# A change to a kernel

A Trainium2 kernel in raw Bass. Each change is traced through the code before it is run; then its result is given, and at the end why.

## The kernel

This version passes the check below. Lines that stand in the diff are not repeated here, as marked.

~~~python
import concourse.bass as bass
from concourse import mybir
from contextlib import ExitStack
def stencil_adapter_kernel(nc, x, dt_b, expert_id, A_grid, B_grid, down_W, down_b, up_W, up_b,
                           expert_W, expert_b, domain_emb, ln_gamma, ln_beta, out):
    fp32, i32 = mybir.dt.float32, mybir.dt.int32
    ALU, ACT, AX = mybir.AluOpType, mybir.ActivationFunctionType, mybir.AxisListType
    NB, S, DD = x.shape
    A, E = down_b.shape[0], expert_b.shape[0]
    P = 128
# ... lines 11 to 16 stand in the diff
    V_UPB, V_DOWNB = ROWS, ROWS + CB
    GRAD = (3.0, -3.0, 1.0, 0.0)
    GRAD2 = (4.0, -6.0, 4.0, -1.0)
    EDGE = (-3.0, 4.0, -1.0)
    x_v = x.rearrange("b (p t) d -> b p (t d)", t=T)
    out_v = out.rearrange("b (p t) d -> b p (t d)", t=T)
    grid_v = [g.rearrange("c (p t) d -> c p t d", t=T) for g in (A_grid, B_grid)]
    comb_dram = nc.dram_tensor("comb_dram", [ROWS, P, DD + CB], fp32, kind="Internal").ap()
    ctx = ExitStack()
    with ctx:
        def sb(name, shape, dt=fp32):
            return ctx.enter_context(nc.sbuf_tensor(name, shape, dt))
        def pb(name, shape):
            return ctx.enter_context(nc.psum_tensor(name, shape, fp32))
        def sem(name):
            return ctx.enter_context(nc.semaphore(name))
        c_xp, c_xm, c_yp, c_ym, c_c, c_z = (sb(n, [P, T, DD]) for n in ("c_xp", "c_xm", "c_yp", "c_ym", "c_c", "c_z"))
        c_yghost = sb("c_yghost", [P, 2, T, 4])
# ... lines 35 to 41 stand in the diff
        vecT = sb("vecT", [P, P])
# ... lines 43 to 48 stand in the diff
        U, V, Yp, Ym, C = (sb(n, [P, 2, T, H]) for n in ("U", "V", "Yp", "Ym", "C"))
        Z = sb("Z", [P, T, DD])
        D = sb("D", [P, T, H])
        yg_part = sb("yg_part", [P, 2, T, 4])
        de_part = sb("de_part", [P, 2, T, 3])
        xT = sb("xT", [P, CB, S])
        xbT = sb("xbT", [P, CB, S])
        hT = sb("hT", [A, S])
        comb = sb("comb", [P, 2, DD + CB])
        total = sb("total", [P, 4, 2])
        neg_mean = sb("neg_mean", [P, 4, 2])
        squares = sb("squares", [P, 4, 2])
        spent = sb("spent", [P, 2, DD])
        var = sb("var", [P, 4, 2])
# ... lines 63 to 73 stand in the diff
        upN = U[:, 1, :, :].rearrange("p t h -> p (t h)")[:, 0:DD]
        vec_a = V[:, 0, 0, 0:P]
        vec_b = V[:, 1, 0, 0:P]
        expert = sb("expert", [A, 2, A])
# ... lines 78 to 91 stand in the diff
        comb_stored = [sem(f"comb_stored{k}") for k in range(2)]
        stored = [sem(f"stored{n}") for n in range(4)]
# ... lines 94 to 101 stand in the diff
            with eng.Fori(LEAD // 2, NB // 2 - 1) as i:
                body(i * 2, 0)
                body(i * 2 + 1, 1)
            body(NB - 2, 0), body(NB - 1, 1)
        def pair_of(b, k, h, back):
            q = b * 2 + (h - back)
            return (q, (2 * k + h - back) % 4) if known(q, 0) else None
# ... lines 109 to 127 stand in the diff
                sp.dma_start(expert[:, k, :], expert_W[i * 2 + k]).then_inc(expert_in[k], 16)
            def comb_stores(i, k):
                sp.wait_ge(s["comb_sb_ready"], i * 2 + (k + 1))
                sp.dma_start(comb_dram[i * 2 + k], comb[:, k, :]).then_inc(comb_stored[k], 16)
            for k in range(2):
                expert_loads(0, k)
            with sp.Fori(1, E // 2) as i:
                for k in range(2):
                    expert_loads(i, k)
                    comb_stores(i - 1, k)
            for k in range(2):
                comb_stores(E // 2 - 1, k)
            for k in range(2):
                comb_stores(E // 2, k)
            for k in range(2):
                sp.wait_ge(comb_stored[k], 16 * (E // 2 + 1))
            sp.wait_ge(s["rows_ready"], 1)
            def load_comb(b, k):
                e = sp.value_load(rows[0:1, bass.ds(b, 1)], min_val=0, max_val=ROWS - 1)
                sp.dma_start(comb[:, k, :], comb_dram[bass.ds(e, 1), :, :].rearrange("a p d -> p (a d)")).then_inc(comb_in[k], 16)
            load_comb(0, 0)
            def store_pair(q, slot):
                b2, th = q
                n = slot
                src = g[:, n, :, :].rearrange("p a d -> p (a d)")
                sp.dma_start(out_v[bass.ds(b2, 1), :, th * 2 * DD:(th + 1) * 2 * DD].rearrange("a p d -> p (a d)"),
                             src).then_inc(stored[n], 16)
            def body(b, k):
# ... lines 156 to 164 stand in the diff
                    for back, th in ((3, 1), (2, 0)):
                        if known(b, back):
                            sp.wait_ge(s["out_ready"], (b - back) * 2 + (th + 1))
                            store_pair((b - back, th), (2 * (k - back) + th) % 4)
            all_batches(sp, body)
            for q in range(2 * NB - 5, 2 * NB):
                sp.wait_ge(s["out_ready"], q + 1)
                store_pair((q // 2, q % 2), q % 4)
            for n in range(4):
                sp.wait_ge(stored[n], 16 * (NB // 2))
        @block.gpsimd
        def _(pool):
            pool.memset(wide[:, :], 0.0).then_inc(s["seeded"], 1)
            for tile, value in ((minus_half, -0.5), (one_over_d, 1.0 / DD), (eps, EPS)):
                pool.memset(tile[:, :], value).then_inc(s["seeded"], 1)
# ... lines 180 to 201 stand in the diff
                pool.wait_ge(s["var_done"], q + 1)
                pool.tensor_tensor(out=var_eps[:, n, :], in0=var[:, n, :], in1=eps[:, :], op=ALU.add).then_inc(s["ve_done"], 1)
                pool.wait_ge(s["ve_done"], q + 1)
                pool.tensor_tensor(out=rstd[:, n, :], in0=var_eps[:, n, :], in1=minus_half[:, :], op=ALU.pow).then_inc(s["rstd_ready"], 1)
            def body(b, k):
                for h in range(2):
                    products(b, k, h)
            all_batches(pool, body)
            for q in range(2 * NB - 5, 2 * NB):
                inverse_deviation(q, q % 4)
        @block.scalar
# ... lines 213 to 219 stand in the diff
            act.wait_ge(s["zeroed"], 3)
            act.dma_start(vec_a[0:E, :], expert_b).then_inc(s["vecs_in"], 16)
            act.dma_start(vec_b[0:E, :], domain_emb).then_inc(s["vecs_in"], 16)
            act.dma_start(vec_b[KEEP0:KEEP0 + 1, :], domain_emb[0:1, :]).then_inc(s["vecs_in"], 16)
# ... lines 224 to 253 stand in the diff
                act.activation(comb[:, k, DD:DD + CB], biasT[:, :, bass.ds(i * 2 + k, 1)].rearrange("p c a -> p (c a)"), ACT.Copy)
                act.activation(comb[:, k, 0:DD], src, ACT.Copy).then_inc(s["comb_sb_ready"], 1)
            def comb_row(i, k):
                act.wait_ge(s["comb_ps_ready"], i * 2 + (k + 1))
                comb_out(i, k, y_ps[2 + k][:, :])
            for k in range(2):
                comb_row(0, k)
            with act.Fori(1, E // 2) as i:
                for k in range(2):
                    comb_row(i, k)
            for k in range(2):
                comb_out(E // 2, k, upT[:, :])
            def statistics(q, n):
                if known(q):
                    act.wait_ge(s["squares_done"], q * 2)
                for j in range(2):
                    act.wait_ge(s["y_ready"], q * 2 + (j + 1))
                    act.activation(spent[:, j, :], y_ps[2 * (n % 2) + j][:, :], ACT.Identity,
                                   accum_out=total[:, n, j:j + 1]).then_inc(s["total_done"], 1)
                act.wait_ge(s["total_done"], q * 2 + 2)
                act.activation(neg_mean[:, n, :], total[:, n, :], ACT.Copy, scale=-1.0 / DD).then_inc(s["mean_done"], 1)
                act.wait_ge(s["mean_done"], q + 1)
                for j in range(2):
                    act.activation(spent[:, j, :], y_ps[2 * (n % 2) + j][:, :], ACT.Square, bias=neg_mean[:, n, j:j + 1],
# ... lines 278 to 283 stand in the diff
                    act.wait_ge(s["h_ready"], b + 0)
                    act.wait_ge(s["xb_ready"], b * CB)
                for c in range(CB):
# ... lines 287 to 295 stand in the diff
                act.wait_ge(s["x_taken"], b * CB + CB)
# ... lines 297 to 308 stand in the diff
            pe.wait_ge(s["wide_ready"], 1)
            pe.wait_ge(s["down_in"], 16)
            for c in range(CB):
                last = pe.transpose(x_ps[0][:, c * P:c * P + P], downN[:, c * P:c * P + P], ident)
            last.then_inc(s["weights_t"], 1)
            pe.wait_ge(s["up_in"], 16)
            for c in range(CB):
# ... lines 316 to 322 stand in the diff
                last = pe.matmul(y_ps[0][:, c * P:c * P + ROWS], upT[:, c * P:c * P + P], vecT[:, 0:ROWS], start=True, stop=True)
            last.then_inc(s["bias_ps"], 1)
            def comb_row(i, k):
                pe.wait_ge(expert_in[k], i * 16 + 16)
                if known(i):
                    pe.wait_ge(s["comb_sb_ready"], i * 2 + (k - 1))
                pe.matmul(y_ps[2 + k][:, :], expert[:, k, :], upT[:, :], start=True, stop=True).then_inc(s["comb_ps_ready"], 1)
            for k in range(2):
                comb_row(0, k)
            with pe.Fori(1, E // 2) as i:
                for k in range(2):
                    comb_row(i, k)
            def stencil(b, k, h):
                if h == 0:
                    pe.wait_ge(f_in[k], batch_loads(b, k))
# ... lines 338 to 346 stand in the diff
                    for t in range(T):
                        add(f[:, k, t, cols], t, start=(t == 0))
                    for t in range(T):
                        add(C[:, h, t, loc], t)
                    for t in range(T):
                        add(Yp[:, h, t, loc], t)
                    for t in range(T):
                        add(Ym[:, h, t, loc], t)
                    for t in range(T):
                        add(U[:, h, t, loc], (t - 1) % T, shift_up if t == 0 else None)
                    for t in range(T):
# ... lines 358 to 364 stand in the diff
                for t in (2 * th, 2 * th + 1):
                    if t == 0:
                        pe.wait_ge(s["hid_ready"], b + 1)
                        pe.wait_ge(comb_in[k], batch_combs(b, k))
                        pe.wait_ge(s["xb_ready"], b * CB + CB)
                    if known(b):
                        pe.wait_ge(s["g_done"], (b - 1) * T + (t + 1))
                    pe.matmul(y_ps[t][:, :], hT[:, t * P:t * P + P], comb[:, k, 0:DD], start=True, stop=False, skip_group_check=True)
                    for c in range(CB):
# ... lines 374 to 392 stand in the diff
        @block.vector
        def _(dve):
            dve.memset(vec_a, 0.0).then_inc(s["zeroed"], 1)
# ... lines 396 to 407 stand in the diff
            dve.wait_ge(s["idx_step"], 3)
            dve.tensor_tensor(out=idx_w[:, 3, :], in0=idx_w[:, 0, :], in1=idx_w[:, 1, :], op=ALU.add).then_inc(s["idx_step"], 1)
            dve.wait_ge(s["idx_step"], 4)
# ... lines 411 to 417 stand in the diff
                    r = j if side == 0 else 3 - j
                    col = j if side == 0 else DD - 4 + j
                    sign = 1.0 if side == 0 else -1.0
                    w = c_yghost[:, side, :, j]
                    dve.tensor_scalar(w, c_yp[:, :, col], 0.5 * GRAD2[r], None, ALU.mult).then_inc(s["edge_ready"], 1)
                    n_edge += 1
                    if GRAD[r]:
                        dve.wait_ge(s["edge_ready"], n_edge)
# ... lines 426 to 463 stand in the diff
                                                  op0=ALU.mult, op1=ALU.mult))
                    step(dve.scalar_tensor_tensor(out=rb0[:, r, :], in0=rb0[:, r, :], scalar=w_grad2[:, r:r + 1], in1=rf[:, r, :],
# ... lines 466 to 478 stand in the diff
                    step(dve.tensor_scalar(e, z[:, col:col + 1], -sign * EDGE[0], None, ALU.mult))
                    settle()
                    for jj, wgt in ((j1, EDGE[1]), (j2, EDGE[2])):
# ... lines 482 to 488 stand in the diff
                dve.wait_ge(s["u_ready"], b + 1)
                if known(b):
                    dve.wait_ge(s["x_ready"], (b - 1) * CB + (2 * h + 2))
                z0, z1 = (0, H + 1) if h == 0 else (H + 1, DD)
                dve.tensor_tensor(out=Z[:, :, z0:z1], in0=u[:, k, :, z0:z1], in1=c_z[:, :, z0:z1], op=ALU.mult).then_inc(s["z_done"], 1)
# ... lines 494 to 500 stand in the diff
                else:
                    dve.tensor_tensor(out=D[:, :, 0:H - 1], in0=Z[:, :, H + 1:DD], in1=Z[:, :, H - 1:DD - 2], op=ALU.subtract).then_inc(s["d_done"], 1)
                dve.wait_ge(s["edge_parts"], n + 1)
# ... lines 504 to 515 stand in the diff
                for j in range(2):
                    dve.wait_ge(s["squares_done"], q * 2 + (j + 1))
                    dve.scalar_tensor_tensor(out=g[:, n, j, :], in0=y_ps[2 * (n % 2) + j][:, :], scalar=neg_mean[:, n, j:j + 1],
                                             in1=gamma[:, :], op0=ALU.add, op1=ALU.mult).then_inc(s["g_done"], 1)
            def finish(q, n):
                dve.wait_ge(s["rstd_ready"], q + 1)
                dve.wait_ge(s["g_done"], q * 2 + 2)
                for j in range(2):
                    last = dve.scalar_tensor_tensor(out=g[:, n, j, :], in0=g[:, n, j, :], scalar=rstd[:, n, j:j + 1], in1=beta[:, :],
                                                    op0=ALU.mult, op1=ALU.add)
                last.then_inc(s["out_ready"], 1)
            def norm_slot(b, k, h):
                for back, what in ((4, centre), (5, finish)):
                    q = pair_of(b, k, h, back)
                    if q:
                        what(*q)
            def body(b, k):
                for h in range(2):
                    row_terms(b, k, h)
                    if isinstance(b, int) and (b, h) == (0, 0):
                        row_ghosts()
                    norm_slot(b, k, h)
            dve.wait_ge(s["weights_t"], 2)
            all_batches(dve, body)
            for m in range(5):
                q = 2 * NB - 4 + m
                if q < 2 * NB:
                    centre(q, q % 4)
                finish(q - 1, (q - 1) % 4)
_INS = ['x', 'condB_dt', 'itok_B_0_15', 'L0_cond_A_grid', 'L0_cond_B_grid', 'L1_cond_down_W', 'L1_cond_down_b',
        'L1_cond_up_W', 'L1_cond_up_b', 'L1_cond_expert_W', 'L1_cond_expert_b', 'L1_cond_domain_emb',
        'L1_cond_ln_gamma', 'L1_cond_ln_beta']
def kernel(**inputs):
    import numpy as _np
    import concourse.bacc as _bacc
    from concourse import mybir as _mybir
    from concourse.bass_utils import run_bass_kernel_spmd as _run
    nc = _bacc.Bacc("TRN2", target_bir_lowering=False, num_devices=1)
    arrays, args = {}, []
    for name in _INS:
        a = _np.ascontiguousarray(inputs[name])
        arrays[f"in_{name}_dram"] = a
        args.append(nc.dram_tensor(f"in_{name}_dram", a.shape, _mybir.dt.from_np(a.dtype), kind="ExternalInput").ap())
    args.append(nc.dram_tensor("out_0_dram", inputs["x"].shape, _mybir.dt.float32, kind="ExternalOutput").ap())
    stencil_adapter_kernel(nc, *args)
    r = _run(nc, [arrays], core_ids=[0])
    return r.results[0]["out_0_dram"]
~~~

## The check

Each version is built for the chip and then run in the instruction-level simulator with its race detector on. The run must end, and the outputs must be finite and agree with the reference within bounds. A version can fail by a data race, a semaphore race, a deadlock, NaN or inf, wrong values, a read of memory that it has not written, or a refusal by the build. The simulator fills memory that was never written with NaN and refuses most reads of bytes that still belong to an earlier tile.

## Change 1, to the kernel above

~~~diff
--- before.py
+++ after.py
@@ -11,6 +11,7 @@
     T = S // P
     CB = DD // P
     H = DD // 2
+    EDGE_OPS = 20
     LEAD = 4
     EPS = 1e-5
     KEEP0, KEEPN, ROWS = E, E + 1, E + 2
@@ -35,7 +36,7 @@
         c_dedge = sb("c_dedge", [P, 2, T, 3])
         wide = sb("wide", [P, P + 4])
         ident, shift_up, shift_down = wide[:, 2:P + 2], wide[:, 3:P + 3], wide[:, 1:P + 1]
-        dts = sb("dts", [P, NB])
+        dts = sb("dts", [P, 2])
         gamma, beta = sb("gamma", [P, DD]), sb("beta", [P, DD])
         downT = sb("downT", [P, CB, A])
         upT = sb("upT", [A, DD])
@@ -43,6 +44,7 @@
         biasT = sb("biasT", [P, CB, ROWS])
         rows = sb("rows", [1, NB], i32)
         ghosts = sb("ghosts", [P, DD])
+        picks = sb("picks", [P, 2 * NB])
         minus_half, one_over_d, eps = (sb(n, [P, 2]) for n in ("minus_half", "one_over_d", "eps"))
         f = sb("f", [P, 2, T, DD])
         u = sb("u", [P, 2, T, DD])
@@ -63,11 +65,10 @@
         var_eps = sb("var_eps", [P, 4, 2])
         rstd = sb("rstd", [P, 4, 2])
         g = sb("g", [P, 4, 2, DD])
-        rf = sb("rf", [2 * NB, T, DD])
-        rb2 = sb("rb2", [2 * NB, T, DD])
-        ra0, rb0 = xT[0:2 * NB, :, :], xbT[0:2 * NB, :, :]
-        w_grad, w_grad2, w_z = (sb(n, [2 * NB, 4]) for n in ("w_grad", "w_grad2", "w_z"))
-        dt2 = sb("dt2", [2 * NB, 1])
+        rf, rb2 = (sb(n, [P, 2, DD]) for n in ("rf", "rb2"))
+        ra0, rb0 = xT[:, 0:2, :], xbT[:, 0:2, :]
+        w_grad, w_grad2, w_z = (sb(n, [P, 2]) for n in ("w_grad", "w_grad2", "w_z"))
+        dt2 = sb("dt2", [P, 1])
         halfX, halfY = g[:, 0:2, :, :], g[:, 2:4, :, :]
         flat = lambda v: v.rearrange("p a b d -> p (a b d)")
         downN = U[:, 0, :, :].rearrange("p t h -> p (t h)")[:, 0:DD]
@@ -78,14 +79,15 @@
         idx_i = sb("idx_i", [1, NB], i32)
         idx_w = sb("idx_w", [1, 4, NB])
         x_ps = [pb(f"x_ps{n}", [P, S]) for n in range(2)]
-        h_ps = pb("h_ps", [A, S])
+        u_ps = pb("u_ps", [P, T, H])
         y_ps = [pb(f"y_ps{n}", [P, DD]) for n in range(T)]
-        names = ("grid_in small_in border_in vecs_in zeroed seeded wide_ready down_in up_in "
-                 "half_ready coef_ready edge_ready weights_t weights_ready vec_sum vec_t vec_ready bias_ps bias_ready "
+        names = ("small_in border_in vecs_in zeroed seeded wide_ready down_in up_in "
+                 "half_ready sum_ready c_ready z_ready coef_ready edge_ready weights_t weights_ready vec_sum vec_t vec_ready bias_ps bias_ready "
                  "comb_ps_ready comb_sb_ready border_step ghosts_ready idx_step rows_ready "
-                 "u_ready z_done d_done xp_done edge_parts edges_done xm_done uv_done y_done "
+                 "picks_ready u_ready u_ps_ready z_done d_done xp_done edge_parts edges_done xm_done uv_done y_done "
                  "x_ready x_taken xb_ready h_ready hid_ready y_ready total_done mean_done squares_done g_done var_done ve_done rstd_ready out_ready")
         s = {n: sem(n) for n in names.split()}
+        grid_in = {n: sem(f"grid_in_{n}") for n in ("A0", "B0", "A1", "B1", "B2")}
         f_in = [sem(f"f_in{k}") for k in range(2)]
         comb_in = [sem(f"comb_in{k}") for k in range(2)]
         expert_in = [sem(f"expert_in{k}") for k in range(2)]
@@ -94,8 +96,9 @@
         def known(n, least=1):
             return not isinstance(n, int) or n >= least
         def batch_loads(b, k):
+            return (b - k) * 16 + 32
+        def batch_combs(b, k):
             return (b - k) * 8 + 16
-        batch_combs = batch_loads
         def all_batches(eng, body):
             for b in range(LEAD):
                 body(b, b % 2)
@@ -109,19 +112,24 @@
         block = ctx.enter_context(nc.Block())
         @block.sync
         def _(sp):
-            sp.dma_start(c_ym[:, :, :], grid_v[0][1]).then_inc(s["grid_in"], 16)
-            sp.dma_start(c_yp[:, :, :], grid_v[1][1]).then_inc(s["grid_in"], 16)
-            sp.dma_start(c_xp[:, :, :], grid_v[1][0]).then_inc(s["grid_in"], 16)
-            sp.dma_start(c_xm[:, :, :], grid_v[0][0]).then_inc(s["grid_in"], 16)
-            sp.dma_start(c_z[:, :, :], grid_v[1][2]).then_inc(s["grid_in"], 16)
+            sp.dma_start(c_xp[:, :, :], grid_v[1][0]).then_inc(grid_in["B0"], 16)
+            sp.dma_start(c_xm[:, :, :], grid_v[0][0]).then_inc(grid_in["A0"], 16)
+            sp.dma_start(c_yp[:, :, :], grid_v[1][1]).then_inc(grid_in["B1"], 16)
+            sp.dma_start(c_ym[:, :, :], grid_v[0][1]).then_inc(grid_in["A1"], 16)
             sp.dma_start(f[:, 0, :, :], x_v[0]).then_inc(f_in[0], 16)
+            sp.dma_start(dts[:, 0:1], dt_b[0:1].partition_broadcast(P)).then_inc(f_in[0], 16)
+            sp.dma_start(c_z[:, :, :], grid_v[1][2]).then_inc(grid_in["B2"], 16)
+            for m in range(2):
+                for side in range(2):
+                    r0 = 2 * m + (0, S - 4)[side]
+                    p0 = 2 * NB * m + NB * side
+                    p1 = p0 + NB
+                    sp.dma_start(rf[p0:p1, :, :], x[:, r0:r0 + 2, :]).then_inc(s["border_in"], 16)
+                    sp.dma_start(dt2[p0:p1, :], dt_b.rearrange("(b a) -> b a", a=1)).then_inc(s["border_in"], 16)
+                    for dst, src in ((ra0[p0:p1], A_grid[0]), (rb0[p0:p1], B_grid[0]), (rb2[p0:p1, :, :], B_grid[2])):
+                        sp.dma_start(dst, src[r0:r0 + 2, :].partition_broadcast(NB)).then_inc(s["border_in"], 16)
             sp.dma_start(f[:, 1, :, :], x_v[1]).then_inc(f_in[1], 16)
-            for side, r0 in ((0, 0), (1, S - 4)):
-                p0, p1 = side * NB, (side + 1) * NB
-                sp.dma_start(rf[p0:p1, :, :], x[:, r0:r0 + 4, :]).then_inc(s["border_in"], 16)
-                sp.dma_start(dt2[p0:p1, :], dt_b.rearrange("(b a) -> b a", a=1)).then_inc(s["border_in"], 16)
-                for dst, src in ((ra0[p0:p1], A_grid[0]), (rb0[p0:p1], B_grid[0]), (rb2[p0:p1, :, :], B_grid[2])):
-                    sp.dma_start(dst, src[r0:r0 + 4, :].partition_broadcast(NB)).then_inc(s["border_in"], 16)
+            sp.dma_start(dts[:, 1:2], dt_b[1:2].partition_broadcast(P)).then_inc(f_in[1], 16)
             def expert_loads(i, k):
                 if known(i):
                     sp.wait_ge(s["comb_ps_ready"], i * 2 + (k - 1))
@@ -156,9 +164,11 @@
                 last = isinstance(b, int) and b == NB - 1
                 if not last:
                     if known(b):
+                        following = b + 1 if isinstance(b, int) else sp.snap(b + 1)
                         sp.wait_ge(s["x_ready"], b * CB)
-                        sp.dma_start(f[:, 1 - k, :, :], x_v[bass.ds(b + 1, 1), :, :].rearrange("a p d -> p (a d)")
+                        sp.dma_start(f[:, 1 - k, :, :], x_v[bass.ds(following, 1), :, :].rearrange("a p d -> p (a d)")
                                      ).then_inc(f_in[1 - k], 16)
+                        sp.dma_start(dts[:, 1 - k:2 - k], dt_b[bass.ds(following, 1)].partition_broadcast(P)).then_inc(f_in[1 - k], 16)
                         sp.wait_ge(s["y_ready"], b * T)
                     load_comb(b + 1, 1 - k)
                 if known(b, 2):
@@ -180,22 +190,28 @@
             pool.wait_ge(s["seeded"], 1)
             pool.affine_select(out=wide[:, :], in_=wide[:, :], compare_op=ALU.not_equal, fill=1.0,
                                base=2, pattern=[[-1, P + 4]], channel_multiplier=1).then_inc(s["wide_ready"], 1)
-            pool.wait_ge(s["coef_ready"], 6)
+            pool.wait_ge(s["half_ready"], 2)
+            pool.tensor_tensor(out=c_c[:, :, :], in0=halfX.rearrange("p a b d -> p (a b) d"), in1=halfY.rearrange("p a b d -> p (a b) d"),
+                               op=ALU.add).then_inc(s["sum_ready"], 1)
+            pool.wait_ge(s["coef_ready"], 4)
             pool.wait_ge(s["vec_t"], 1)
             def products(b, k, h):
                 J = slice(H * h, H * h + H)
                 pool.wait_ge(s["u_ready"], b + 1)
                 if known(b):
                     pool.wait_ge(s["x_ready"], (b - 1) * CB + (2 * h + 2))
-                pool.tensor_tensor(out=V[:, h, :, :], in0=u[:, k, :, J], in1=c_xm[:, :, J], op=ALU.mult).then_inc(s["xm_done"], 1)
+                a, lo, n = (1, 0, H - 1) if h == 0 else (0, H - 1, H)
+                pool.tensor_tensor(out=Ym[:, h, :, a:a + n], in0=u[:, k, :, lo:lo + n], in1=c_ym[:, :, lo:lo + n], op=ALU.mult)
                 q = pair_of(b, k, h, 5)
                 if q:
                     inverse_deviation(*q)
-                a, lo, n = (1, 0, H - 1) if h == 0 else (0, H - 1, H)
-                pool.tensor_tensor(out=Ym[:, h, :, a:a + n], in0=u[:, k, :, lo:lo + n], in1=c_ym[:, :, lo:lo + n], op=ALU.mult)
                 lo, n = (1, H) if h == 0 else (H + 1, H - 1)
-                pool.tensor_tensor(out=Yp[:, h, :, 0:n], in0=u[:, k, :, lo:lo + n], in1=c_yp[:, :, lo:lo + n], op=ALU.mult)
-                pool.tensor_tensor(out=C[:, h, :, :], in0=u[:, k, :, J], in1=c_c[:, :, J], op=ALU.mult).then_inc(s["y_done"], 1)
+                last = pool.tensor_tensor(out=Yp[:, h, :, 0:n], in0=u[:, k, :, lo:lo + n], in1=c_yp[:, :, lo:lo + n], op=ALU.mult)
+                if h == 0:
+                    if isinstance(b, int) and b == 0:
+                        pool.wait_ge(s["c_ready"], 1)
+                    last = pool.tensor_tensor(out=C[:, h, :, :], in0=u[:, k, :, J], in1=c_c[:, :, J], op=ALU.mult)
+                last.then_inc(s["y_done"], 1)
             def inverse_deviation(q, n):
                 pool.wait_ge(s["squares_done"], q * 2 + 2)
                 pool.tensor_tensor(out=var[:, n, :], in0=squares[:, n, :], in1=one_over_d[:, :], op=ALU.mult).then_inc(s["var_done"], 1)
@@ -213,7 +229,6 @@
         def _(act):
             act.dma_start(downN, down_W).then_inc(s["down_in"], 16)
             act.dma_start(upN.rearrange("p (c a) -> p c a", c=CB), up_W.rearrange("(c p) a -> p c a", p=P)).then_inc(s["up_in"], 16)
-            act.dma_start(dts[:, :], dt_b.partition_broadcast(P)).then_inc(s["small_in"], 16)
             act.dma_start(idx_i[:, :], expert_id.rearrange("(a b) -> a b", a=1)).then_inc(s["small_in"], 16)
             act.dma_start(gamma[:, :], ln_gamma.partition_broadcast(P)).then_inc(s["small_in"], 16)
             act.dma_start(beta[:, :], ln_beta.partition_broadcast(P)).then_inc(s["small_in"], 16)
@@ -224,30 +239,40 @@
             act.dma_start(vec_b[KEEPN:KEEPN + 1, :], domain_emb[E - 1:E, :]).then_inc(s["vecs_in"], 16)
             act.dma_start(vec_b[V_UPB:V_UPB + CB, :], up_b.rearrange("(c p) -> c p", p=P)).then_inc(s["vecs_in"], 16)
             act.dma_start(vec_b[V_DOWNB:V_DOWNB + 1, :], down_b.rearrange("(a p) -> a p", a=1)).then_inc(s["vecs_in"], 16)
-            act.wait_ge(s["grid_in"], 80)
+            act.wait_ge(grid_in["B0"], 16)
+            act.activation(flat(halfX), c_xp[:, :, :].rearrange("p t d -> p (t d)"), ACT.Copy, scale=0.5).then_inc(s["half_ready"], 1)
+            act.wait_ge(grid_in["B1"], 16)
             act.activation(flat(halfY), c_yp[:, :, :].rearrange("p t d -> p (t d)"), ACT.Copy, scale=0.5).then_inc(s["half_ready"], 1)
-            act.activation(flat(halfX), c_xp[:, :, :].rearrange("p t d -> p (t d)"), ACT.Copy, scale=0.5).then_inc(s["half_ready"], 1)
             def scale_by_dt(b, k):
                 act.wait_ge(f_in[k], batch_loads(b, k))
                 if known(b, 2):
                     act.wait_ge(s["uv_done"], (b - 1) * 2)
                     act.wait_ge(s["y_done"], (b - 1) * 2)
                 act.activation(u[:, k, :, :].rearrange("p t d -> p (t d)"), f[:, k, :, :].rearrange("p t d -> p (t d)"),
-                               ACT.Copy, scale=dts[:, bass.ds(b, 1)]).then_inc(s["u_ready"], 1)
+                               ACT.Copy, scale=dts[:, k:k + 1]).then_inc(s["u_ready"], 1)
+            def scale_half(b, k, h):
+                if known(b) or h:
+                    act.wait_ge(s["uv_done"], b * 2 + h)
+                act.activation(u_ps[:, :, :], f[:, k, :, H * h:H * h + H], ACT.Copy,
+                               scale=dts[:, k:k + 1]).then_inc(s["u_ps_ready"], 1)
+            scale_by_dt(0, 0)
+            scale_half(0, 0, 0)
+            act.wait_ge(s["edge_ready"], EDGE_OPS)
+            act.activation(c_z[:, :, :].rearrange("p t d -> p (t d)"), c_z[:, :, :].rearrange("p t d -> p (t d)"), ACT.Copy, scale=0.25).then_inc(s["z_ready"], 1)
+            act.wait_ge(s["sum_ready"], 1)
+            act.activation(c_c[:, :, :].rearrange("p t d -> p (t d)"), c_c[:, :, :].rearrange("p t d -> p (t d)"), ACT.Copy, scale=-2.0).then_inc(s["c_ready"], 1)
             act.wait_ge(s["weights_t"], 1)
             act.activation(downT[:, :, :].rearrange("p c a -> p (c a)"), x_ps[0][:, :], ACT.Copy).then_inc(s["weights_ready"], 1)
             act.wait_ge(s["weights_t"], 2)
             act.activation(upT[:, :], x_ps[1][:, :], ACT.Copy).then_inc(s["weights_ready"], 1)
             act.wait_ge(s["vec_t"], 1)
-            act.activation(vecT[:, :], h_ps[:, 0:P], ACT.Copy).then_inc(s["vec_ready"], 1)
+            act.activation(vecT[:, :], y_ps[1][:, 0:P], ACT.Copy).then_inc(s["vec_ready"], 1)
             act.wait_ge(s["vec_ready"], 1)
             act.wait_ge(s["bias_ps"], 1)
             for c in range(CB):
                 act.activation(biasT[:, c, :], y_ps[0][:, c * P:c * P + ROWS], ACT.Identity,
                                bias=vecT[:, V_UPB + c:V_UPB + c + 1]).then_inc(s["bias_ready"], 1)
             act.wait_ge(s["bias_ready"], CB)
-            act.wait_ge(s["small_in"], 64)
-            scale_by_dt(0, 0)
             def comb_out(i, k, src):
                 if known(i):
                     act.wait_ge(comb_stored[k], i * 16)
@@ -278,6 +303,9 @@
                                    accum_out=squares[:, n, j:j + 1]).then_inc(s["squares_done"], 1)
             def body(b, k):
                 last = isinstance(b, int) and b == NB - 1
+                scale_half(b, k, 1)
+                if known(b, 2):
+                    statistics((b - 2) * 2 + 1, (2 * k + 1) % 4)
                 if not last:
                     scale_by_dt(b + 1, 1 - k)
                 if known(b):
@@ -287,9 +315,12 @@
                     act.wait_ge(s["x_ready"], b * CB + (c + 1))
                     if isinstance(b, int) and b == 0 and c == 0:
                         act.wait_ge(s["ghosts_ready"], 1)
-                    act.activation(xT[:, c, :], x_ps[c % 2][:, :], ACT.Relu).then_inc(s["x_taken"], 1)
-                    if c == 1 and known(b):
-                        statistics((b - 1) * 2, (2 * (k - 1)) % 4)
+                    act.activation(xT[:, c, :], x_ps[(c + k) % 2][:, :], ACT.Relu).then_inc(s["x_taken"], 1)
+                    if c == 1:
+                        if known(b):
+                            statistics((b - 1) * 2, (2 * (k - 1)) % 4)
+                        if not last:
+                            scale_half(b + 1, 1 - k, 0)
                 act.wait_ge(comb_in[k], batch_combs(b, k))
                 if known(b):
                     act.wait_ge(s["y_ready"], b * T)
@@ -297,12 +328,10 @@
                 for c in range(CB):
                     act.activation(xbT[:, c, :], xT[:, c, :], ACT.Identity,
                                    bias=comb[:, k, DD + c:DD + c + 1]).then_inc(s["xb_ready"], 1)
-                if known(b):
-                    statistics((b - 1) * 2 + 1, (2 * (k - 1) + 1) % 4)
                 act.wait_ge(s["h_ready"], b + 1)
-                act.activation(hT[:, :], h_ps[:, :], ACT.Gelu, bias=vecT[:, V_DOWNB:V_DOWNB + 1]).then_inc(s["hid_ready"], 1)
+                act.activation(hT[:, :], x_ps[(CB + k) % 2][:, :], ACT.Gelu, bias=vecT[:, V_DOWNB:V_DOWNB + 1]).then_inc(s["hid_ready"], 1)
             all_batches(act, body)
-            for q in range(2 * NB - 2, 2 * NB):
+            for q in range(2 * NB - 3, 2 * NB):
                 statistics(q, q % 4)
         @block.tensor
         def _(pe):
@@ -316,7 +345,7 @@
                 last = pe.transpose(x_ps[1][:, c * P:c * P + P], upN[:, c * P:c * P + P], ident)
             last.then_inc(s["weights_t"], 1)
             pe.wait_ge(s["vec_sum"], 1)
-            pe.transpose(h_ps[:, 0:P], vec_a, ident).then_inc(s["vec_t"], 1)
+            pe.transpose(y_ps[1][:, 0:P], vec_a, ident).then_inc(s["vec_t"], 1)
             pe.wait_ge(s["weights_ready"], 2)
             pe.wait_ge(s["vec_ready"], 1)
             for c in range(CB):
@@ -338,9 +367,11 @@
                 pe.wait_ge(s["y_done"], b * 2 + (h + 1))
                 pe.wait_ge(s["uv_done"], b * 2 + (h + 1))
                 for c in (2 * h, 2 * h + 1):
-                    if known(b) or c >= 2:
+                    if c >= 2:
                         pe.wait_ge(s["x_taken"], b * CB + (c - 1))
-                    bank, cols, loc = x_ps[c % 2], slice(c * P, c * P + P), slice((c % 2) * P, (c % 2) * P + P)
+                    elif known(b):
+                        pe.wait_ge(*((s["x_taken"], b * CB), (s["hid_ready"], b + 0))[c])
+                    bank, cols, loc = x_ps[(c + k) % 2], slice(c * P, c * P + P), slice((c % 2) * P, (c % 2) * P + P)
                     def add(term, t_out, shift=None, start=False):
                         pe.matmul(bank[:, t_out * P:t_out * P + P], term, ident if shift is None else shift, start=start, stop=False,
                                   is_transpose=(shift is None), skip_group_check=True)
@@ -358,7 +389,7 @@
                         add(V[:, h, t, loc], (t + 1) % T, shift_down if t == T - 1 else None)
                     if isinstance(b, int) and b == 0 and c == 0:
                         pe.wait_ge(s["ghosts_ready"], 1)
-                    pick = wide[:, 2:P + 2].rearrange("p (s b) -> p b s", b=NB)[:, bass.ds(b, 1), 0:2].rearrange("p a s -> p (a s)")
+                    pick = picks[:, :].rearrange("p (s b) -> p b s", b=NB)[:, bass.ds(b, 1), :].rearrange("p a s -> p (a s)")
                     pe.matmul(bank[:, 0:S:S - 1], ghosts[:, cols], pick, start=False, stop=True,
                               skip_group_check=True).then_inc(s["x_ready"], 1)
             def up(b, k, th):
@@ -374,19 +405,17 @@
                         last = pe.matmul(y_ps[t][:, c * P:c * P + P], xbT[:, c, t * P:t * P + P], ident, start=False,
                                          stop=(c == CB - 1), is_transpose=True, skip_group_check=True)
                     last.then_inc(s["y_ready"], 1)
-            def down(b):
+            def down(b, k):
                 pe.wait_ge(s["x_taken"], b * CB + CB)
-                if known(b):
-                    pe.wait_ge(s["hid_ready"], b + 0)
                 for c in range(CB):
-                    last = pe.matmul(h_ps[:, :], downT[:, c, :], xT[:, c, :], start=(c == 0), stop=(c == CB - 1))
+                    last = pe.matmul(x_ps[(CB + k) % 2][:, :], downT[:, c, :], xT[:, c, :], start=(c == 0), stop=(c == CB - 1))
                 last.then_inc(s["h_ready"], 1)
             def body(b, k):
                 for h in range(2):
                     stencil(b, k, h)
                     if known(b):
                         up(b - 1, 1 - k, h)
-                down(b)
+                down(b, k)
             all_batches(pe, body)
             for th in range(2):
                 up(NB - 1, 1, th)
@@ -396,12 +425,15 @@
             dve.memset(vec_b, 0.0).then_inc(s["zeroed"], 1)
             dve.memset(ghosts[:, :], 0.0).then_inc(s["zeroed"], 1)
             for r in range(4):
+                p0, col = 2 * NB * (r // 2), slice(r % 2, r % 2 + 1)
                 for w, first, last, scale in ((w_grad, GRAD[r], -GRAD[3 - r], 0.5), (w_grad2, GRAD2[r], GRAD2[3 - r], 0.5),
                                               (w_z, GRAD[r], -GRAD[3 - r], 0.25)):
-                    dve.memset(w[0:NB, r:r + 1], first * scale)
-                    dve.memset(w[NB:2 * NB, r:r + 1], last * scale).then_inc(s["border_step"], 1)
+                    dve.memset(w[p0:p0 + NB, col], first * scale)
+                    dve.memset(w[p0 + NB:p0 + 2 * NB, col], last * scale).then_inc(s["border_step"], 1)
             n_border = [12]
-            dve.wait_ge(s["small_in"], 64)
+            dve.wait_ge(s["wide_ready"], 1)
+            dve.tensor_tensor(out=picks[:, :], in0=ident[:, 0:2 * NB], in1=ident[:, 2 * NB:4 * NB], op=ALU.add).then_inc(s["picks_ready"], 1)
+            dve.wait_ge(s["small_in"], 48)
             dve.tensor_scalar(idx_w[:, 0, :], idx_i[:, :], 0.0, float(E - 1), ALU.max, ALU.min).then_inc(s["idx_step"], 1)
             dve.tensor_scalar(idx_w[:, 1, :], idx_i[:, :], 0.0, float(KEEP0), ALU.is_lt, ALU.mult).then_inc(s["idx_step"], 1)
             dve.tensor_scalar(idx_w[:, 2, :], idx_i[:, :], float(E - 1), float(KEEPN - (E - 1)), ALU.is_gt, ALU.mult).then_inc(s["idx_step"], 1)
@@ -411,7 +443,18 @@
             dve.tensor_tensor(out=rows[:, :], in0=idx_w[:, 3, :], in1=idx_w[:, 2, :], op=ALU.add).then_inc(s["rows_ready"], 1)
             dve.wait_ge(s["vecs_in"], 96)
             dve.tensor_tensor(out=vec_a, in0=vec_a, in1=vec_b, op=ALU.add).then_inc(s["vec_sum"], 1)
-            dve.wait_ge(s["grid_in"], 80)
+            def grids(plus, minus, half, n):
+                hv = half.rearrange("p a b d -> p (a b) d")
+                dve.wait_ge(s["half_ready"], n + 1)
+                dve.scalar_tensor_tensor(out=plus[:, :, :], in0=minus[:, :, :], scalar=-0.5, in1=hv,
+                                         op0=ALU.mult, op1=ALU.add).then_inc(s["coef_ready"], 1)
+                dve.wait_ge(s["coef_ready"], 1 + 2 * n)
+                dve.scalar_tensor_tensor(out=minus[:, :, :], in0=minus[:, :, :], scalar=0.5, in1=hv,
+                                         op0=ALU.mult, op1=ALU.add).then_inc(s["coef_ready"], 1)
+            dve.wait_ge(grid_in["A0"], 16)
+            grids(c_xp, c_xm, halfX, 0)
+            dve.wait_ge(grid_in["A1"], 16)
+            dve.wait_ge(grid_in["B1"], 16)
             n_edge = 0
             for side in range(2):
                 for j in range(4):
@@ -426,38 +469,31 @@
                         dve.scalar_tensor_tensor(out=w, in0=c_ym[:, :, col], scalar=0.5 * sign * GRAD[r], in1=w,
                                                  op0=ALU.mult, op1=ALU.add).then_inc(s["edge_ready"], 1)
                         n_edge += 1
+            dve.wait_ge(s["edge_ready"], n_edge)
+            grids(c_yp, c_ym, halfY, 1)
+            dve.wait_ge(grid_in["B2"], 16)
+            for side in range(2):
                 for j in range(3):
                     r = j if side == 0 else 2 - j
                     col = j if side == 0 else DD - 3 + j
                     sign = 1.0 if side == 0 else -1.0
                     dve.tensor_scalar(c_dedge[:, side, :, j], c_z[:, :, col], 0.25 * sign * EDGE[r], None, ALU.mult).then_inc(s["edge_ready"], 1)
                     n_edge += 1
-            dve.wait_ge(s["edge_ready"], n_edge)
-            dve.scalar_tensor_tensor(out=c_c[:, :, :], in0=c_xp[:, :, :], scalar=-1.0, in1=c_yp[:, :, :],
-                                     op0=ALU.mult, op1=ALU.subtract).then_inc(s["coef_ready"], 1)
-            dve.tensor_scalar(c_z[:, :, :], c_z[:, :, :], 0.25, None, ALU.mult).then_inc(s["coef_ready"], 1)
-            dve.wait_ge(s["coef_ready"], 2)
-            for n, (plus, minus, half) in enumerate(((c_yp, c_ym, halfY), (c_xp, c_xm, halfX))):
-                dve.wait_ge(s["half_ready"], n + 1)
-                hv = half.rearrange("p a b d -> p (a b) d")
-                dve.scalar_tensor_tensor(out=plus[:, :, :], in0=minus[:, :, :], scalar=-0.5, in1=hv,
-                                         op0=ALU.mult, op1=ALU.add).then_inc(s["coef_ready"], 1)
-                dve.wait_ge(s["coef_ready"], 3 + 2 * n)
-                dve.scalar_tensor_tensor(out=minus[:, :, :], in0=minus[:, :, :], scalar=0.5, in1=hv,
-                                         op0=ALU.mult, op1=ALU.add).then_inc(s["coef_ready"], 1)
-            dve.wait_ge(s["coef_ready"], 6)
+            assert n_edge == EDGE_OPS
+            dve.wait_ge(s["edge_ready"], EDGE_OPS)
+            dve.wait_ge(s["coef_ready"], 4)
+            dve.wait_ge(s["z_ready"], 1)
             def row_ghosts():
-                R = 2 * NB
                 def step(ins):
                     ins.then_inc(s["border_step"], 1)
                     n_border[0] += 1
                 def settle():
                     dve.wait_ge(s["border_step"], n_border[0])
-                dve.wait_ge(s["border_in"], 160)
+                dve.wait_ge(s["border_in"], 20 * 16)
                 settle()
                 step(dve.tensor_scalar(rf[:, :, :], rf[:, :, :], dt2[:, :], None, ALU.mult))
                 settle()
-                for r in range(4):
+                for r in range(2):
                     step(dve.scalar_tensor_tensor(out=rb2[:, r, :], in0=rb2[:, r, :], scalar=w_z[:, r:r + 1], in1=rf[:, r, :],
                                                   op0=ALU.mult, op1=ALU.mult))
                     step(dve.scalar_tensor_tensor(out=ra0[:, r, :], in0=ra0[:, r, :], scalar=w_grad[:, r:r + 1], in1=rf[:, r, :],
@@ -466,13 +502,10 @@
                                                   op0=ALU.mult, op1=ALU.mult))
                 settle()
                 step(dve.tensor_tensor(out=ra0[:, :, :], in0=ra0[:, :, :], in1=rb0[:, :, :], op=ALU.add))
-                step(dve.tensor_tensor(out=rb2[:, 0:2, :], in0=rb2[:, 0:2, :], in1=rb2[:, 2:4, :], op=ALU.add))
-                settle()
-                step(dve.tensor_tensor(out=ra0[:, 0:2, :], in0=ra0[:, 0:2, :], in1=ra0[:, 2:4, :], op=ALU.add))
                 step(dve.tensor_tensor(out=rb2[:, 0, :], in0=rb2[:, 0, :], in1=rb2[:, 1, :], op=ALU.add))
                 settle()
                 step(dve.tensor_tensor(out=ra0[:, 0, :], in0=ra0[:, 0, :], in1=ra0[:, 1, :], op=ALU.add))
-                z, d = rb2[:, 0, :], rb2[:, 2, :]
+                z, d = rb2[:, 0, :], rb2[:, 1, :]
                 step(dve.tensor_tensor(out=d[:, 1:DD - 1], in0=z[:, 0:DD - 2], in1=z[:, 2:DD], op=ALU.subtract))
                 for col, j1, j2, sign in ((0, 1, 2, 1.0), (DD - 1, DD - 2, DD - 3, -1.0)):
                     e = d[:, col:col + 1]
@@ -482,7 +515,7 @@
                         step(dve.scalar_tensor_tensor(out=e, in0=z[:, jj:jj + 1], scalar=-sign * wgt, in1=e, op0=ALU.mult, op1=ALU.add))
                         settle()
                 dve.wait_ge(s["zeroed"], 3)
-                dve.tensor_tensor(out=ghosts[0:R, :], in0=ra0[:, 0, :], in1=d, op=ALU.add).then_inc(s["ghosts_ready"], 1)
+                dve.tensor_tensor(out=ghosts[:, :], in0=ra0[:, 0, :], in1=d, op=ALU.add).then_inc(s["ghosts_ready"], 1)
             def row_terms(b, k, h):
                 n = b * 2 + h
                 J = slice(H * h, H * h + H)
@@ -494,7 +527,6 @@
                 e4, e3 = ((0, 4), (0, 3)) if h == 0 else ((DD - 4, DD), (DD - 3, DD))
                 dve.tensor_tensor(out=yg_part[:, h, :, :], in0=u[:, k, :, e4[0]:e4[1]], in1=c_yghost[:, h, :, :], op=ALU.mult)
                 dve.tensor_tensor(out=de_part[:, h, :, :], in0=u[:, k, :, e3[0]:e3[1]], in1=c_dedge[:, h, :, :], op=ALU.mult).then_inc(s["edge_parts"], 1)
-                dve.tensor_tensor(out=U[:, h, :, :], in0=u[:, k, :, J], in1=c_xp[:, :, J], op=ALU.mult).then_inc(s["xp_done"], 1)
                 dve.wait_ge(s["z_done"], n + 1)
                 if h == 0:
                     dve.tensor_tensor(out=D[:, :, 1:H], in0=Z[:, :, 2:H + 1], in1=Z[:, :, 0:H - 1], op=ALU.subtract).then_inc(s["d_done"], 1)
@@ -504,12 +536,19 @@
                 ghost, edge = (Ym[:, h, :, 0:1], D[:, :, 0:1]) if h == 0 else (Yp[:, h, :, H - 1:H], D[:, :, H - 1:H])
                 dve.tensor_reduce(ghost, yg_part[:, h, :, :], AX.X, ALU.add)
                 dve.tensor_reduce(edge, de_part[:, h, :, :], AX.X, ALU.add).then_inc(s["edges_done"], 1)
+                dve.wait_ge(s["u_ps_ready"], n + 1)
+                if h == 1:
+                    if isinstance(b, int) and b == 0:
+                        dve.wait_ge(s["c_ready"], 1)
+                    dve.tensor_tensor(out=C[:, h, :, :], in0=u_ps[:, :, :], in1=c_c[:, :, J], op=ALU.mult)
+                dve.tensor_tensor(out=U[:, h, :, :], in0=u_ps[:, :, :], in1=c_xp[:, :, J], op=ALU.mult).then_inc(s["xp_done"], 1)
+                dve.tensor_tensor(out=u_ps[:, :, :], in0=u_ps[:, :, :], in1=c_xm[:, :, J], op=ALU.mult).then_inc(s["xm_done"], 1)
                 dve.wait_ge(s["d_done"], n + 1)
+                dve.wait_ge(s["edges_done"], n + 1)
                 dve.wait_ge(s["xp_done"], n + 1)
-                dve.wait_ge(s["edges_done"], n + 1)
                 dve.tensor_tensor(out=U[:, h, :, :], in0=U[:, h, :, :], in1=D[:, :, :], op=ALU.add)
                 dve.wait_ge(s["xm_done"], n + 1)
-                dve.tensor_tensor(out=V[:, h, :, :], in0=V[:, h, :, :], in1=D[:, :, :], op=ALU.subtract).then_inc(s["uv_done"], 1)
+                dve.tensor_tensor(out=V[:, h, :, :], in0=u_ps[:, :, :], in1=D[:, :, :], op=ALU.subtract).then_inc(s["uv_done"], 1)
             def centre(q, n):
                 if known(q, 4):
                     dve.wait_ge(stored[n], (q - n) * 4)
~~~

### Trace

1. The hunks, in order.
- EDGE_OPS = 20. `dts` becomes [P,2]. `picks` is new. `rf`, `rb2`, `ra0`, `rb0` and the `w_*` weights become two rows on 128 partitions.
- PSUM: `h_ps` goes and `u_ps` [P,T,H] comes. Semaphores `grid_in[...]`, `sum_ready`, `c_ready`, `z_ready`, `picks_ready` and `u_ps_ready` are added.
- `batch_loads` gets 32 per batch. SP reorders its grid, dt and border DMAs, and loads dt per batch.
- Pool forms the `c_c` sum, drops the V product, and does C for h=0 only.
- ACT: halves, `scale_half`, c_z and c_c scaling; `scale_by_dt(0, 0)` moves earlier; statistics are reordered.
- PE: `vec_a` goes to `y_ps[1]`, bank parity becomes (c+k)%2, and `down` uses `x_ps[(CB+k)%2]`.
- DVE: `picks`, `grids`, two-row ghosts, and U, V and C(h=1) formed from `u_ps`.

2. Shapes and PSUM. The old four-row `ra0` from xT and the T-row `rf` fit T = CB = 4, hence S = DD = 512 and H = 256. `x_ps` takes 2 banks, `u_ps` 4·256·4 = 4096 bytes = 2 banks, and `y_ps` 4: exactly 8. SBUF shrinks, since `rf` and `rb2` halve. GpSimd has no PSUM port, by the Trainium skill's PSUM page. Its remaining operands are u, c_*, halves, Ym, Yp and C, all SBUF. Each DVE product takes only one PSUM tensor, `u_ps`, in fp32.

3. Border rows. The DMAs number 2·2·5 = 20, and the wait is `20 * 16`. Row r sits at partition base 2·NB·(r//2), column r%2, as the memsets have it. `picks` adds ident[0:2NB] and ident[2NB:4NB], so the matmul sums the halves. With 4·NB = 128 every partition is loaded; NB is not printed, but `ghosts[:, :]` and the slice `2 * NB:4 * NB` fit NB = 32. No wait names `picks_ready`. PE's `ghosts_ready` wait is met by a later DVE instruction, and that queue is strict FIFO.

4. Coefficients. Does anything overwrite a grid too soon? `halfX` is increment 1 and `halfY` increment 2; `grids` waits n+1, matching the new order. `coef_ready` runs 1,2,3,4 with inner waits 1 and 3. Edge operations: 7 per side for y gives 14, plus 6 for c_z, hence 20. ACT scales c_z only after `edge_ready` 20, and DVE waits `z_ready`. c_c becomes −2·(0.5·B0+0.5·B1), the old value. Pool at h=0 and DVE at h=1 wait `c_ready`. `small_in` loses one DMA and its wait drops to 48.

5. Loads. f_in[k] receives two DMAs of 16, and (b−k)·16+32 gives 32 for b=0 and 64 for b=2, both full totals. SP reloads slot 1−k after `x_ready` b·CB. That implies the previous batch's `uv_done` and so both its `scale_half` reads of f and dts.

6. Banks. Batch 0: c = 0..3 use 0,1,0,1 and down uses 0. Batch 1: c=0 uses bank 1 after `x_taken` 4; c=1 uses bank 0 after `hid_ready` 1, so Gelu has read it. The same alternation carries through the loop to batch NB−1.

7. Could the new ACT order hang? In body(b), `scale_half(b,k,1)` wants `uv_done` 2b+1, from DVE row_terms(b,0). Its `u_ps` input was scaled in body(b−1) at c==1. Statistics of 2b−3 want `y_ready` 4b−4, from up(b−2,1) in PE body(b−1). That needs `g_done` from norm_slot(b−1,1), fed by statistics at the head of ACT body(b−1). All point backwards. Statistics run 0; 1,2; 3,4; ... 2NB−5,2NB−4; then the tail 2NB−3 to 2NB−1, each once and in order. No cycle appears.

8. `u_ps` reuse: ACT rewrites it after `uv_done`, DVE reads it after `u_ps_ready`, and the in-place product is separated from its read by `xm_done`. U and C(h=1) are covered by DVE's wait on `x_ready`.

9. V has a new writer. `vec_a` is `V[:, 0, 0, 0:P]`, and PE reads it in `pe.transpose(y_ps[1][:, 0:P], vec_a, ident).then_inc(s["vec_t"], 1)`. Formerly the first overwrite was Pool's V product, after `pool.wait_ge(s["vec_t"], 1)`. That write is removed and Pool's wait stays behind on Pool. Now DVE's first write is in row_terms(0,0): `dve.tensor_tensor(out=V[:, h, :, :], in0=u_ps[:, :, :], in1=D[:, :, :], op=ALU.subtract)`. What puts it after the transpose?

10. Among DVE's waits before that write:
- `weights_t` 2 is incremented by the upN transposes, which PE issues before it waits `vec_sum` and transposes `vec_a`; it says nothing about the later read.
- `u_ready` 1 once came after ACT's `act.wait_ge(s["vec_t"], 1)`, because `scale_by_dt(0, 0)` stood below it. It now stands above, and so does `scale_half(0, 0, 0)`, which gives `u_ps_ready` 1.
- `z_ready` comes from ACT's c_z scaling, also above the `vec_t` wait.
- `z_done`, `edge_parts`, `edges_done`, `d_done`, `xp_done` and `xm_done` are DVE's own.
- `half_ready` comes from ACT, also above the `vec_t` wait, and `coef_ready` is DVE's own. `c_ready` is waited only at h=1, and does not depend on `vec_t` either.
- For b=0, `known(b)` is false, so `x_ready` is skipped.

None carries `vec_t`. The engines synchronise only through semaphores, as the Trainium skill's architecture overview says.

11. Size of the window: after `weights_t` 2 PE needs only `vec_sum`, already given, so its read normally comes well before DVE's several large products end. Values would probably survive; the order is still absent on every schedule, for bytes V[:,0,0,0:128]. The neighbouring U overlays `downN` and `upN`, and those reads are closed by `weights_t` 2. `vec_b` in V[:,1] is read only by DVE itself before it is overwritten.

12. Weighing: loads, counts, banks and waits for the new stencil hold up. The one fault is the write of V by DVE against PE's read of `vec_a`, left open by moving V off Pool while moving `scale_by_dt(0, 0)` above the `vec_t` wait. A detector that follows semaphore order should report it in the first batch; only a detector that goes by observed timing would let it by. The forecast is a data race.

Verdict before the run: it fails with a data race (chance of passing: 17 in 100).

### Result

The version failed with a data race.

~~~text
RaceCondition: Single-core race (core 0)
WRITE(V) without proper synchronization with prior op READ(V) which is PE instruction #9, but this WRITE is only synchronized with PE instructions through #8.
Prior Instruction I-1175 :  PE Matmult wait:S[vec_sum]>=1 out=[dt.float32@y_ps1_set:[[512, 128], [1, 128]]] in=[dt.float32@wide_set+2:[[132, 128], [1, 128]], dt.float32@V_set:[[2048, 128], [1, 128]]] start_tensor_calc=True stop_tensor_calc=True is_transpose=True tile_size=(128, 128) tile_position=(0, 0)  update:S[vec_t]++1
Current Instruction I-2510 : DVE TensorTensor wait:S[xm_done]>=1 out=[dt.float32@V_set:[[2048, 128], [1, 1024]]] in=[dt.float32@u_ps_set:[[1024, 128], [1, 1024]], dt.float32@D_set:[[1024, 128], [1, 1024]]] op=AluOpType.subtract  update:S[uv_done]++1
~~~

## Trying a fix

Steps 9 and 10 found it. PE #9, I-1175, is the `vec_a` transpose raising `vec_t`; I-2510 is DVE's subtract into V, ordered only through PE #8, likely the last `upN` transpose behind `weights_t` 2. DVE needs its own `vec_t` wait before the batches.

~~~diff
--- before.py
+++ after.py
@@ -576,4 +576,5 @@
                     norm_slot(b, k, h)
             dve.wait_ge(s["weights_t"], 2)
+            dve.wait_ge(s["vec_t"], 1)
             all_batches(dve, body)
             for m in range(5):
~~~

`vec_t` is raised by the transpose itself, so the wait puts every DVE write of V after that read. No cycle arises: PE needs only `wide_ready`, `down_in`, `up_in` and `vec_sum`, and DVE gives `vec_sum` earlier. `vec_t` is never raised again, and counts and memory stay as they are. The remaining risk is a second fault behind the first, in the reordered `u_ps`, bank or statistics traffic; the recounted waits there hold. Chance of passing: 88 in 100.

The patched version passed the check.

The pass confirms that DVE lacked an order after the `vec_a` transpose, and that the check finds no second fault behind it; the patched version was not run on a chip. The added wait covers DVE's batch writes of V, not every DVE write of V: the memsets and the addition that raises `vec_sum` stand before it, and the transpose itself waits for `vec_sum`. It cures the fault and keeps the whole change. The wait stands before all of DVE's batch work, though only the V write needs it, so products that could overlap the transpose are held. Pool's own `vec_t` wait guards no write in the printed lines and could go.

## Why change 1 failed

The rule comes from the Trainium skill's architecture overview: engines run independently and are ordered only by semaphores. A wait on one engine therefore protects a buffer only against that engine's later instructions and what is ordered after them.

Before the change V had its cover from `pool.wait_ge(s["vec_t"], 1)`, ahead of Pool's product, and `u_ready` implied the transpose as well.

On a chip the order is equally absent, but after `weights_t` 2 PE needs only `vec_sum`, which DVE gives before its own `weights_t` wait, while DVE has several large products first, so wrong values look unlikely; not run.

The trace in hindsight. Steps 9 and 10 decided it, and both hold. Recounts hold: 7 + 7 + 6 = 20 edge operations, 20 border DMAs, 2 + 2 + 4 = 8 banks, `y_ready` 4b−4. Step 11's view that the read normally comes first is a timing guess, which the result does not settle. NB = 32 in step 3 rests on slice shapes. Step 2's list of Pool's remaining operands is incomplete: it leaves out `wide` and those of `inverse_deviation`, such as `squares`, `var` and `rstd`, which are in SBUF too, so its conclusion stands. The patched version passes with the banks, loads and statistics order that steps 5 to 8 closed, so in the simulator those doubts are settled.

To carry over. When a product moves to another engine, list the waits its old engine held before the first overwrite of an aliased buffer, and check that the new engine reaches each of them, including those it once inherited through a producer that the same change moves earlier.
